# A change to a kernel

A Trainium2 kernel in raw Bass. Each change is traced through the code before it is run; then its result is given, and at the end why.

## The inputs

From the reference program:

~~~python
kernel_name = 'mk_gnn_resnorm_d4_gnn_r64_3a9c32'
~~~

The reference program's inputs, by name, type and shape:

~~~text
x: float32 [100000, 32]
src: int32 [25000]
dst: int32 [25000]
edge_type_86: int32 [25000]
edge_weight: float32 [25000]
L1_gnn_w: float32 [4, 32, 32]
L1_gnn_fc_w: float32 [1, 64]
L1_gnn_fc_b: float32 [1]
L1_gnn_bias: float32 [32]
L2_gnn_weight: float32 [16, 32, 32]
L2_gnn_w_comp: float32 [86, 16]
L2_gnn_self_loop_weight: float32 [32, 32]
L2_gnn_A1_w: float32 [32, 32]
L2_gnn_A1_b: float32 [32]
L2_gnn_A2_w: float32 [32, 32]
L2_gnn_A2_b: float32 [32]
L2_gnn_rel_emb: float32 [86, 32]
~~~

## The kernel

This version passes the check below. Parts that the changes do not touch are left out, as marked.

~~~python
from contextlib import ExitStack, contextmanager
import concourse.bass as bass
from concourse import mybir
ALU = mybir.AluOpType
ACT = mybir.ActivationFunctionType
AX = mybir.AxisListType
F32 = mybir.dt.float32
F16 = mybir.dt.float16
BF16 = mybir.dt.bfloat16
I32 = mybir.dt.int32
P = 128
BIG = 1.0e30
EPS = 1e-5
class Steps:
    def __init__(self, eng, sem, trips=None):
        self.eng, self.sem, self.n, self.off, self.trips, self.dyn = eng, sem, 0, None, trips, 0
    def plus(self, a, b):
        return b if a is None else a + b
    def do(self, ins):
        ins.then_inc(self.sem, 1)
        self.n += 1
    def wait(self, behind=0):
        v = self.off
        if self.dyn:
            v = self.plus(v, self.trips * self.dyn)
        self.eng.wait_ge(self.sem, self.plus(v, self.n - behind))
    def seq(self, ins):
        self.do(ins)
        self.wait()
    @contextmanager
    def loop(self, count, per, dyn=0):
        start, dstart, outer = self.n, self.dyn, self.off
        with self.eng.Fori(0, count) as i:
            self.off = self.plus(outer, i * per if not dyn else i * self.trips * dyn + i * per)
            yield i
            assert (self.n - start, self.dyn - dstart) == (per, dyn), f"a round has {self.n - start}, {self.dyn - dstart}"
            self.off = outer
        self.n, self.dyn = start + per * count, dstart + dyn * count
# ... lines 39 to 47 left out
def gnn_resnorm(nc, x, src, dst, etype, eweight, w1, fc_w, fc_b, bias1, w2, w_comp, w_self, A1w, A1b, A2w, A2b,
                rel_emb, out):
    N, D = x.shape
    E = src.shape[0]
    T = -(-E // P)
# ... lines 53 to 57 left out
    NB_COL = 256
    NA_CH = -(-(N + 1) // (NB_COL * P))
    HB_COL = 512
    HA_CH = -(-(N + 1) // (HB_COL * P))
    NT_ROWS = HA_CH * P * HB_COL
    CU = 4
    CW = 200
    LW = CW + 2 * CU
    TW = D + 4
    ZERO_DMAS = 10
    ZROW = P * CW
    U = 14
    ROUNDS = T // (2 * U)
    LAND = 16 * U
    RW = 48
    ROW1 = 40
    K_STEPS = 10
    ALPHA = 0.1
# ... lines 76 to 79 left out
    CR = NROWS // CH
# ... lines 81 to 84 left out
    with ctx:
        sb = lambda name, shape, dt=F32: ctx.enter_context(nc.sbuf_tensor(name, shape, dt))
        sem = lambda name: ctx.enter_context(nc.semaphore(name))
        nt_d = nc.dram_tensor("node_table", (NT_ROWS, 4), F32).ap()
        agg_d = nc.dram_tensor("appnp_table", (ZROW + 1, D), F32).ap()
        att_d = nc.dram_tensor("attention_table", (ZROW + 1, D), F32).ap()
        rgcn_d = nc.dram_tensor("rgcn_table", (ZROW + 1, D), F32).ap()
        full_d = nc.dram_tensor("sums_by_edge", (ZROW + 1, TW), F32).ap()
        list_d = [nc.dram_tensor("sums_by_list0", (ZROW + 1, TW), F32).ap(),
                  nc.dram_tensor("sums_by_list1", (ZROW + 1, D), F32).ap()]
# ... lines 95 to 98 left out
        bank = [ctx.enter_context(nc.psum_tensor(f"bank{i}", [P, 512], F32)) for i in range(8)]
        XS = sb("XS", [P, T * D])
        XD, YW, SW = sb("XD", [P, T * D]), sb("YW", [P, CW * D]), sb("SW", [P, CW * D])
        Y, S = YW[:, 0:T * D], SW[:, 0:T * D]
        RB = sb("RB", [P, T * RW])
        RC0 = 2 * U
        v3 = lambda t, w=D: t.rearrange("p (t d) -> p t d", d=w)
        XS3, XD3, Y3, S3 = v3(XS[:, :]), v3(XD[:, :]), v3(Y[:, :]), v3(S[:, :])
        ROWS = RB[:, 0:T * ROW1]
        ROWS3 = v3(ROWS, ROW1)
        ring = sb("ring", [P, 2, U * ROW1])
# ... lines 110 to 113 left out
        ew = e_f("ew")
        srcf, dstf = e_f("srcf"), e_f("dstf")
        rows0 = sb("rows0", [P, LW], I32)
# ... lines 117 to 120 left out
        osi, odi = xsi, xdi
# ... lines 122 to 124 left out
        dmask, dfirst, dend = e_f("dmask"), e_f("dfirst"), e_f("dend")
# ... lines 126 to 166 left out
        cring = sb("cring", [P, 2, CU * TW])
        l0x, aidx = sb("l0x", [P, 2 * LW], I32), sb("aidx", [P, 2, 2 * CU], I32)
        l0x4 = l0x[:, :].rearrange("p (m k c) -> p m k c", k=2, c=CU)
        cidx = sb("cidx", [P, 2, CU], I32)
# ... lines 171 to 179 left out
        trips_i = [sb(f"trips{v}", [P, 1], I32) for v in range(2)]
# ... lines 181 to 217 left out
        car = sb("car", [P, D])
        tl = sb("tl", [P, D])
        RC = 2 * U
        sq_y, sq_s = YW[:, CR * D:CR * D + 2 * RC * D], RB[:, 0:2 * RC * D]
# ... lines 222 to 239 left out
        s_land = [[sem(f"landed{f}{h}") for h in range(2)] for f in range(2)]
        s_tick = [sem(f"tick_{e}") for e in ("pool", "act", "dve", "pe", "sp")]
# ... lines 242 to 263 left out
        s_tab = sem("table_tile_ready")
# ... lines 265 to 278 left out
        s_lslot = [sem(f"list{v}_slot_ready") for v in range(2)]
        s_lland = [[sem(f"list{v}_landed{h}") for h in range(2)] for v in range(2)]
        s_lst = [sem(f"list{v}_steps") for v in range(2)]
        s_trips = [sem(f"trips{v}_ready") for v in range(2)]
        s_ltab = [sem(f"list{v}_sums_ready") for v in range(2)]
# ... lines 284 to 289 stand in the diff
        s_attl = sem("attention_by_edge_loaded")
        s_actgo, s_val0 = sem("list0_ready_for_act"), sem("list0_values_copied")
        s_full = sem("sums_by_edge_ready")
        s_fullw = sem("sums_by_edge_written")
# ... lines 294 to 309 left out
        NODE_STEPS = 14
# ... lines 311 to 319 left out
        PASS_X_SRC, PASS_NT_SRC, PASS_X_DST, PASS_ROW, PASS_ATT_SRC, PASS_OUT_DST = range(6)
        def family(n):
            return (0, n) if n < PASS_ROW else (1, n - PASS_ROW)
# ... lines 323 to 330 left out
        def list_dma(pool, v, n, a, b, w, table, scatter=False):
            with pool.Fori(0, n) as i:
                for h in range(2):
                    pool.wait_ge(s_lslot[v], i * 2 + (list_slot_count(a, b, n) + h))
                    pool.sem_inc(s_tick[0], 1)
                    for j in range(CU):
                        off = bass.IndirectOffsetOnAxis(ap=cidx[:, h, j:j + 1], axis=0)
                        row = cring[:, h, j * w:(j + 1) * w]
                        if scatter:
                            pool.indirect_dma_start(out=table, out_offset=off, in_=row, in_offset=None,
                                                    bounds_check=EP - 1, oob_is_err=False).then_inc(s_lland[v][h], 16)
                        else:
                            pool.indirect_dma_start(out=row, out_offset=None, in_=table,
                                                    in_offset=off).then_inc(s_lland[v][h], 16)
        def ring_row(h, j, w):
            return ring[:, h, j * w:(j + 1) * w]
        def dma_pass(pool, n, w, table, scatter=False, limit=None, k=0, f=None):
            f = family(n)[0] if f is None else f
            with pool.Fori(0, ROUNDS) as i:
                for h in range(2):
                    pool.wait_ge(s_slot, i * 2 + k * (2 * ROUNDS) + slot_count(n, 0, h))
                    pool.sem_inc(s_tick[0], 1)
                    for j in range(U):
# ... lines 354 to 357 left out
                        else:
                            pool.indirect_dma_start(out=ring_row(h, j, w), out_offset=None, in_=table,
                                                    in_offset=off).then_inc(s_land[f][h], 16)
        def ring_pass(eng, tick, n, fill, take, k=0, f=None):
            f = family(n)[0] if f is None else f
            for h in range(2):
                fill(0, h).then_inc(s_slot, 1)
            with eng.Fori(0, ROUNDS - 1) as i:
                for h in range(2):
# ... lines 367 to 369 left out
                    fill(i + 1, h).then_inc(s_slot, 1)
            for h in range(2):
                eng.wait_ge(s_land[f][h], k * (LAND * ROUNDS) + land_count(n, ROUNDS - 1))
                eng.sem_inc(tick, 1)
                take(ROUNDS - 1, h).then_inc(s_actp, 1)
# ... lines 375 to 391 left out
        def _(sp):
# ... lines 393 to 423 left out
            for tab in list_d:
                flat = tab[0:ZROW, :].rearrange("(p j) w -> p (j w)", p=P)
                width = CW * tab.shape[1]
                for at_ in range(0, width, width // 2):
                    sp.dma_start(flat[:, at_:at_ + width // 2], RB[:, 0:width // 2]).then_inc(s_expzw, 16)
# ... lines 429 to 435 left out
            def node_store(c, b=0):
                sp.wait_ge(s_nok, c + 1)
                sp.sem_inc(s_tick[4], 1)
                sp.dma_start(node_rows(out, c), nxs[b][0:NODE_P, :]).then_inc(s_nout, 16)
            def node_stored(c):
                sp.wait_ge(s_nout, c * 16 + 16)
                sp.sem_inc(s_tick[4], 1)
            def node_chunk(c):
# ... lines 444 to 450 left out
            def write_table(tab, n, k=0):
                sp.wait_ge(s_tab, k + n)
                sp.sem_inc(s_tick[4], 1)
                sp.dma_start(dense(tab, D), S[:, :]).then_inc(s_tabw, 16)
# ... lines 455 to 457 left out
            def write_list(v, n, tile, w, k=0):
                sp.wait_ge(s_ltab[v], k + 1)
                sp.sem_inc(s_tick[4], 1)
                rw = 2 * CU * w
                with sp.Fori(0, n) as i:
                    sp.dma_start(wide(list_d[v], w, CW)[:, bass.ds(i * rw, rw)],
                                 tile[:, bass.ds(i * rw, rw)]).then_inc(s_ltabw[v], 16)
            sp.wait_ge(s_trips[0], 1)
            n0 = sp.value_load(trips_i[0][0:1, 0:1], min_val=1, max_val=CW // (2 * CU))
# ... lines 467 to 475 left out
            sp.dma_start(Y, dense(exp_d, D)).then_inc(s_expl, 16)
# ... lines 477 to 488 left out
            for h in range(2):
                sp.wait_ge(s_aput[h], n0 * (16 * CU))
                sp.sem_inc(s_tick[4], 1)
            sp.dma_start(S[:, :], dense(attd_d, D)).then_inc(s_attl, 16)
# ... lines 493 to 497 left out
        def _(pool):
# ... lines 499 to 507 left out
            pool.affine_select(out=up[:, :], in_=up[:, :], compare_op=ALU.is_gt, fill=0.0, base=0,
                               pattern=[[1, P]], channel_multiplier=-1).then_inc(s_const, 1)
            pool.affine_select(out=low[:, :], in_=low[:, :], compare_op=ALU.is_gt, fill=0.0, base=0,
# ... lines 511 to 526 left out
            n0 = pool.value_load(trips_i[0][0:1, 0:1], min_val=1, max_val=CW // (2 * CU))
            pool.wait_ge(s_fullw, 16)
            list_dma(pool, 0, n0, 0, 0, TW, full_d[:, :])
            pool.wait_ge(s_payw, 16)
            pool.wait_ge(s_trips[1], 1)
            n1 = pool.value_load(trips_i[1][0:1, 0:1], min_val=1, max_val=CW // (2 * CU))
            list_dma(pool, 1, n1, 0, 0, 4, pay_d[:, :])
            pool.wait_ge(s_ltabw[0], n0 * 16)
            pool.sem_inc(s_tick[0], 1)
            list_dma(pool, 1, n1, 1, 1, TW, list_d[0][:, :])
            with pool.Fori(0, K_STEPS - 4) as k:
                pool.wait_ge(s_ltabw[1], k * n1 * 16 + n1 * 16)
                pool.sem_inc(s_tick[0], 1)
                list_dma(pool, 1, n1, k + 2, k + 2, D, list_d[1][:, :])
            pool.wait_ge(s_ltabw[1], n1 * (16 * (K_STEPS - 3)))
# ... lines 542 to 549 stand in the diff
                    if not first:
                        pool.wait_ge(s_aput[h], i * (16 * CU))
                        pool.sem_inc(s_tick[0], 1)
                    pool.tensor_copy(out=aidx[:, h, :], in_=l0x[:, bass.ds(i * (4 * CU) + h * (2 * CU), 2 * CU)]
                                     ).then_inc(s_aidx, 1)
                    pool.wait_ge(s_aidx, i * 2 + (h + 1))
                    pool.sem_inc(s_tick[0], 1)
                    for j in range(CU):
                        pool.indirect_dma_start(out=ring_row(h, j, D), out_offset=None, in_=att_d[:, :],
                                                in_offset=bass.IndirectOffsetOnAxis(ap=aidx[:, h, j:j + 1], axis=0)
                                                ).then_inc(s_aget[h], 16)
                for h in range(2):
                    pool.wait_ge(s_aget[h], i * (16 * CU) + 16 * CU)
                    pool.sem_inc(s_tick[0], 1)
                    for j in range(CU):
                        pool.indirect_dma_start(out=attd_d[:, :], out_offset=bass.IndirectOffsetOnAxis(
                            ap=aidx[:, h, CU + j:CU + j + 1], axis=0), in_=ring_row(h, j, D), in_offset=None,
# ... lines 567 to 569 left out
            with pool.Fori(1, n0) as i:
                att_trip(i)
            for h in range(2):
                pool.wait_ge(s_aput[h], n0 * (16 * CU))
                pool.sem_inc(s_tick[0], 1)
            dma_pass(pool, PASS_ATT_SRC, D, att_d[:, :])
            def out_src_slot(n, b):
                pool.wait_ge(s_oslot, n + 1)
                pool.sem_inc(s_tick[0], 1)
                for t in range(U):
                    pool.indirect_dma_start(out=out[:, :], out_offset=bass.IndirectOffsetOnAxis(
                        ap=oidx[:, b, t:t + 1], axis=0), in_=oring[b][:, t * D:(t + 1) * D], in_offset=None,
                        bounds_check=N - 1, oob_is_err=False).then_inc(s_oland[b], 16)
            pool.wait_ge(s_nout, 16 * CH)
            with pool.Fori(0, ROUNDS) as k:
# ... lines 585 to 591 stand in the diff
            for h in range(2):
                pool.wait_ge(s_land[1][h], land_count(PASS_OUT_DST, ROUNDS - 1))
        def bc3(ap, n):
            return ap.unsqueeze(2).to_broadcast([ap.shape[0], ap.shape[1], n])
        def mid(ap, n):
            return ap.unsqueeze(1).to_broadcast([ap.shape[0], n, ap.shape[1]])
        @block.vector
        def _(dve):
            st = Steps(dve, s_dve)
            tick = s_tick[2]
# ... lines 602 to 605 left out
            st.do(V.memset(ew[:, :], 0.0))
# ... lines 607 to 708 left out
            def rank_batch(i, b, last=False):
# ... lines 710 to 713 left out
                at_ = 0
# ... lines 715 to 740 left out
            def stepped_ring_pass(n, fill, take, per, round_work=None, extra=0, last_work=None, between=None,
                                  before_fill=None, next_fill=None, filled=False, landed=None):
                f = family(n)[0]
                if before_fill and not filled:
                    before_fill(0)
                if not filled:
                    for h in range(2):
                        fill(0, h).then_inc(s_slot, 1)
                if between:
                    between()
                with st.loop(ROUNDS - 1, 2 * per + extra) as i:
                    if before_fill:
                        before_fill(i + 1)
                    for h in range(2):
                        dve.wait_ge(s_land[f][h], i * LAND + land_count(n, 0))
                        dve.sem_inc(tick, 1)
                        take(i, h)
                        fill(i + 1, h).then_inc(s_slot, 1)
                    if round_work:
                        round_work(i)
                for h in range(2):
                    dve.wait_ge(s_land[f][h], land_count(n, ROUNDS - 1))
                    dve.sem_inc(tick, 1)
                    take(ROUNDS - 1, h)
                    if next_fill:
                        next_fill(0, h).then_inc(s_slot, 1)
                if landed:
                    landed()
                if last_work:
                    last_work(ROUNDS - 1)
# ... lines 771 to 774 left out
            def copy_take(dest, w=D):
                def take(i, h):
                    st.do(V.tensor_scalar(cols(dest, i, h, w), slot(h, w), 0.0, None, ALU.add))
                    st.wait()
                    dve.sem_inc(tick, 1)
# ... lines 780 to 816 left out
            def carries():
                dve.sem_inc(s_tail, 1)
                ncarry[0] += 1
                dve.wait_ge(s_carry, ncarry[0])
# ... lines 821 to 875 left out
            def chunk(t, i, w=D):
                return t[:, bass.ds(i * (RC * w), RC * w)].rearrange("p (t d) -> p t d", d=w)
            cols2 = lambda t, i: t[:, bass.ds(i * RC, RC)]
            def norm_chunk(tiles, i, ratio=None, sq_area=sq_y):
                k = len(tiles)
                part = lambda t, m: t[:, m * RC:(m + 1) * RC]
                sq = lambda m: sq_area[:, m * RC * D:(m + 1) * RC * D].rearrange("p (t d) -> p t d", d=D)
                dve.sem_inc(tick, 1)
                for m, t in enumerate(tiles):
                    st.do(V.tensor_reduce(part(roots, m), chunk(t, i), AX.X, ALU.add))
                st.wait()
                dve.sem_inc(tick, 1)
                st.seq(V.tensor_scalar(roots[:, 0:k * RC], roots[:, 0:k * RC], 1.0 / D, None, ALU.mult))
                for m, t in enumerate(tiles):
                    st.do(V.tensor_tensor(chunk(t, i), chunk(t, i), bc3(part(roots, m), D), ALU.subtract))
                st.wait()
                for m, t in enumerate(tiles):
                    st.do(V.tensor_tensor(sq(m), chunk(t, i), chunk(t, i), ALU.mult))
                st.wait()
                dve.sem_inc(tick, 1)
                for m, t in enumerate(tiles):
                    st.do(V.tensor_reduce(part(roots, m), sq(m), AX.X, ALU.add))
                st.wait()
                if ratio is not None:
                    st.seq(V.tensor_copy(vs[:, :], part(roots, 0)))
                root()
                if ratio is not None:
                    st.seq(V.tensor_copy(rs[:, :], part(roots, 0)))
                st.seq(V.reciprocal(roots[:, 0:k * RC], roots[:, 0:k * RC]))
                for m, t in enumerate(tiles):
                    st.do(V.tensor_tensor(chunk(t, i), chunk(t, i), bc3(part(roots, m), D), ALU.mult))
                st.wait()
                if ratio is not None:
                    st.seq(V.tensor_copy(part(roots, 0), vs[:, :]))
                    root()
                    st.seq(V.reciprocal(part(roots, 0), part(roots, 0)))
                    st.seq(V.tensor_tensor(cols2(ratio, i), part(roots, 0), rs[:, :], ALU.mult))
            def logits_chunk(t, k, i):
                shape = [P, RC, NH, D]
                lp = lp_s.rearrange("p (t h d) -> p t h d", h=NH, d=D)
                u = u_all[:, k * NH * D:(k + 1) * NH * D].rearrange("p (h d) -> p h d", h=NH)
                st.seq(V.tensor_tensor(lp, chunk(t, i).unsqueeze(2).to_broadcast(shape),
                                       u.unsqueeze(1).to_broadcast(shape), ALU.mult))
                dve.sem_inc(tick, 1)
                z = chunk((z4t, e4t)[k], i, NH)
# ... lines 921 to 933 left out
                    st.seq(V.tensor_reduce(out_, prod[:, 0:P], AX.X, ALU.max))
            CS = [None, None]
            def list_trips(v, act, n):
                st.seq(V.tensor_reduce(tl[:, 0:1], act[:, 0:n], AX.X, ALU.add))
                column_max(car[:, 0:1])
                st.seq(V.tensor_scalar(trips_i[v][:, :], car[:, 0:1], float(2 * CU - 1), None, ALU.add))
                st.seq(V.tensor_scalar(trips_i[v][:, :], trips_i[v][:, :], 3, None, ALU.logical_shift_right))
                st.seq(V.tensor_scalar(trips_i[v][:, :], trips_i[v][:, :], 1, None, ALU.max))
                dve.sem_inc(s_trips[v], 1)
                trips = dve.value_load(trips_i[v][0:1, 0:1], min_val=1, max_val=CW // (2 * CU))
                CS[v] = Steps(dve, s_lst[v], trips)
                return CS[v]
            def make_list(v, act, n, to_row, stride):
                cs = list_trips(v, act, n)
                st.do(V.memset(lkey, 0.0))
# ... lines 949 to 951 left out
                with cs.trip_loop(3) as i:
# ... lines 953 to 956 left out
                    cs.seq(V.tensor_scalar(lval[:, bass.ds(i * 8, 8)], m8[:, :], 0.0, None, ALU.add))
# ... lines 958 to 963 left out
            def shift_list(act, payload, none):
# ... lines 965 to 968 left out
                over = lambda ap: ap.unsqueeze(2).to_broadcast([P, ap.shape[1], 4])
                st.seq(V.tensor_tensor_scan(c, ones[:, 0:1].to_broadcast([P, T]), act, 0.0, ALU.mult, ALU.add))
# ... lines 971 to 1016 left out
            def list_gather(v, cs, m, idx, take, per, between=None):
                n = cs.trips
                fill = lambda i, h: V.tensor_scalar(
                    cidx[:, h, :], idx[:, h * CU:(h + 1) * CU] if isinstance(i, int) else
                    idx[:, bass.ds(i * (2 * CU) + h * CU, CU)], 0.0, None, ALU.add)
                for h in range(2):
                    fill(0, h).then_inc(s_lslot[v], 1)
                if between:
                    between()
                with cs.trip_loop(2 * per) as i:
                    for h in range(2):
                        dve.wait_ge(s_lland[v][h], i * (16 * CU) + (16 * CU) + n_times(n, m, 16 * CU))
                        dve.sem_inc(tick, 1)
                        take(i, h)
                        fill(i + 1, h).then_inc(s_lslot[v], 1)
                dve.wait_ge(s_lslot[v], n_times(n, m, 2) + n * 2 + m * 2 + 2)
                dve.sem_inc(tick, 1)
            def list_scatter(v, cs, a, b, fill):
                n = cs.trips
                with dve.Fori(0, n) as i:
                    for h in range(2):
                        fill(i, h)
                        V.tensor_scalar(cidx[:, h, :], lidx[:, bass.ds(i * (2 * CU) + h * CU, CU)], 0.0, None,
                                        ALU.add).then_inc(s_lslot[v], 1)
                    for h in range(2):
                        dve.wait_ge(s_lland[v][h], n * (16 * CU * a) + i * (16 * CU) + 16 * CU)
# ... lines 1043 to 1045 left out
            def pay_take(v, cs):
                def take(i, h):
                    cs.seq(V.tensor_scalar(chunk4(PAY[v], i, h, 4), cring[:, h, 0:CU * 4].rearrange(
                        "p (j w) -> p j w", w=4), 0.0, None, ALU.add))
                    dve.sem_inc(tick, 1)
# ... lines 1051 to 1062 left out
            def row_take(v, cs, w, z, zw, total, first, times=None):
                pay3 = lambda i, h: chunk4(PAY[v], i, h, 4)[:, :, 1]
                r = lambda h: cring[:, h, 0:CU * w].rearrange("p (j w) -> p j w", w=w)
                def take(i, h):
                    cs.seq(V.tensor_tensor(y4[:, :, :], r(h)[:, :, 0:D], pay3(i, h).unsqueeze(2).to_broadcast(
                        [P, CU, D]), ALU.mult))
                    dve.sem_inc(tick, 1)
                    if z is not None:
                        for j in range(CU):
                            cs.seq(V.scalar_tensor_tensor(
                                out=zr[:, j + 1, :], in0=zr[:, j, :],
                                scalar=lmask[:, bass.ds(i * (2 * CU) + h * CU + j, 1)], in1=y4[:, j, :],
                                op0=ALU.mult, op1=ALU.add))
                            dve.sem_inc(tick, 1)
                        cs.do(V.tensor_scalar(chunk4(z, i, h, zw)[:, :, 0:D], zr[:, 1:CU + 1, :], 0.0, None, ALU.add))
                        cs.do(V.tensor_scalar(zr[:, 0, :], zr[:, CU, :], 0.0, None, ALU.add))
                    if w == TW:
                        cs.do(V.tensor_scalar(lnext[:, bass.ds(i * (2 * CU) + h * CU, CU)], r(h)[:, :, D], 0.0, None,
                                              ALU.add))
                    t = chunk4(total, i, h, D)
                    if first:
                        cs.do(V.tensor_scalar(t, y4[:, :, :], 0.0, None, ALU.add))
                    elif times:
                        cs.do(V.scalar_tensor_tensor(out=t, in0=y4[:, :, :], scalar=times, in1=t, op0=ALU.mult,
                                                     op1=ALU.add))
                    else:
                        cs.do(V.tensor_tensor(t, t, y4[:, :, :], ALU.add))
                    cs.wait()
                    dve.sem_inc(tick, 1)
# ... lines 1092 to 1177 left out
            trips0 = cs.trips
# ... lines 1179 to 1246 left out
            for k in range(K_STEPS - 4):
                st.seq(V.memset(zr[:, :, :], 0.0))
                list_gather(1, cs, k + 2, lidx2, row_take(1, cs, D, SW, D, YW, False), 8,
# ... lines 1250 to 1253 left out
            list_gather(1, cs, K_STEPS - 2, lidx2, row_take(1, cs, D, None, D, YW, False, float(K_STEPS)), 2)
            list_scatter(1, cs, K_STEPS - 1, K_STEPS - 1, fill0)
            dve.sem_inc(s_exp, 1)
            with st.loop(ROUNDS, 3) as i:
                first_parts(i)
            dve.wait_ge(s_expl, 16)
            st.seq(V.tensor_tensor(Y, Y, RB[:, 0:T * D], ALU.add))
            segment_sums(Y3, S3, D, dmask, dfirst)
            dve.sem_inc(s_tab, 1)
            def node_chunk(n, b=0):
                x3, q3, m = v3(nxs[b])[0:NODE_P], nsq3[0:NODE_P], [nr1[0:NODE_P, :]]
                wide = lambda t: t.unsqueeze(2).to_broadcast([NODE_P, CR, D])
# ... lines 1266 to 1277 left out
                st.seq(V.tensor_reduce(m[0], q3, AX.X, ALU.add))
                root()
                st.seq(V.reciprocal(m[0], m[0]))
                st.do(V.tensor_tensor(x3, x3, wide(m[0]), ALU.mult))
# ... lines 1282 to 1290 stand in the diff
                st.seq(V.tensor_copy(u_all[:, :], bank[6][:, 0:2 * NH * D]))
                st.seq(V.reciprocal(t2[:, :], t3[:, :]))
                st.seq(V.tensor_tensor(c1[:, :], c1[:, :], t2[:, :], ALU.mult))
                st.seq(V.tensor_tensor(c1[:, :], c1[:, :], act0[:, :], ALU.mult))
                dve.wait_ge(s_sro, 2)
                st.seq(V.reciprocal(c3[:, :], c3[:, :]))
                st.seq(V.tensor_scalar(c3[:, :], c3[:, :], 1.0 - ALPHA, None, ALU.mult))
                dve.wait_ge(s_tabw, 16)
                spread_back(S3, D, dend, dstf)
                st.seq(V.tensor_tensor(S3, S3, bc3(c3[:, :], D), ALU.mult))
            def row_logits(i):
                logits_chunk(XD, 1, i)
                z, e = chunk(z4t, i, NH), chunk(e4t, i, NH)
                st.seq(V.scalar_tensor_tensor(out=z, in0=z, scalar=b_fcb[:, 0:1], in1=e, op0=ALU.add, op1=ALU.add))
                st.seq(V.scalar_tensor_tensor(out=z, in0=z, scalar=0.2, in1=z, op0=ALU.mult, op1=ALU.max))
            def row_fill(i, h):
                r = ring[:, h, 0:U * ROW1].rearrange("p (t d) -> p t d", d=ROW1)
                V.tensor_scalar(r[:, :, 0:D], cols(XD, i, h, D).rearrange("p (t d) -> p t d", d=D), 0.0, None, ALU.add)
                V.tensor_scalar(r[:, :, D:D + NH], cols(z4t, i, h, NH).rearrange("p (t d) -> p t d", d=NH), 0.0, None,
                                ALU.add)
                V.tensor_scalar(r[:, :, D + NH:D + NH + 1], cols(srcf, i, h).unsqueeze(2), 0.0, None, ALU.add)
                V.tensor_scalar(r[:, :, D + NH + 1:ROW1], cols(srcf, i, h).unsqueeze(2).to_broadcast([P, U, 3]), 0.0,
                                None, ALU.mult)
                return V.tensor_scalar(ridx[:, h, :], cols(posi, i, h), 0.0, None, ALU.add)
            def first_rows():
                row_logits(0)
# ... lines 1317 to 1326 stand in the diff
            x1_chunk(0)
            first_rows()
# ... lines 1329 to 1335 stand in the diff
            st.seq(V.tensor_scalar(ks[:, :], ksrc, 0.0, None, ALU.add))
            segments(ks, smask, sfirst, scar, sbak, neg=sneg, n=5)
            segment_ends(smask, scar, send)
            st.seq(V.tensor_scalar(t1[:, :], smask[:, :], 1.0, BIG, ALU.subtract, ALU.mult))
# ... lines 1340 to 1343 left out
            st.seq(V.tensor_scalar(tl[:, 0:NH], e43[:, T - 1, :], 0.0, None, ALU.add))
# ... lines 1345 to 1348 left out
            st.seq(V.tensor_reduce(car[:, 0:NH], prod[:, :].rearrange("p (h m) -> p h m", h=NH), AX.X, ALU.max))
            st.seq(V.tensor_scalar(t1[:, :], sfirst[:, :], 1.0, BIG, ALU.subtract, ALU.mult))
            for h in range(NH):
                st.do(V.scalar_tensor_tensor(out=e43[:, :, h], in0=t1[:, :], scalar=car[:, h:h + 1], in1=e43[:, :, h],
# ... lines 1353 to 1364 left out
            weighted = (prods[:, 0, :], prods[:, 1, :], S[:, 0:GT * NH * D])
            def head_sum(g, j):
                dve.sem_inc(tick, 1)
                st.do(V.tensor_reduce(Y[:, bass.ds(g * (GT * D), GT * D)].rearrange("p (t o) -> p t o", o=D),
                                      weighted[j % 3].rearrange("p (t o h) -> p t o h", h=NH, o=D), AX.X, ALU.add))
            with st.loop(ROUNDS, 2 * RG) as i:
# ... lines 1371 to 1386 left out
            dve.sem_inc(s_tab, 1)
            def add_take(dest):
                def take(i, h):
                    st.do(V.tensor_tensor(cols(dest, i, h, D), cols(dest, i, h, D), slot(h), ALU.add))
                    st.wait()
                    dve.sem_inc(tick, 1)
# ... lines 1393 to 1428 left out
            def relation_groups(i):
# ... lines 1430 to 1433 left out
                for j in range(RG):
# ... lines 1435 to 1469 left out
                    st.do(V.tensor_scalar(t1[:, bass.ds(g * GT, GT)], sc4[:, :], 1.0 / D ** 0.5, 0.0, ALU.mult, ALU.max))
# ... lines 1471 to 1481 left out
            with st.loop(ROUNDS, 1 + 13 * RG) as i:
                relation_groups(i)
            dve.wait_ge(s_self, NG + 2)
            st.do(V.memset(tl[:, 0:1], 0.0))
            st.wait()
            dve.sem_inc(s_ei, 1)
            dve.wait_ge(s_eo, 2)
            st.seq(V.tensor_tensor(Y3, Y3, bc3(t1[:, :], D), ALU.mult))
            segment_sums(Y3, Y3, D, dmask, dfirst)
# ... lines 1491 to 1521 stand in the diff
                def fill(i, h):
                    V.tensor_scalar(slot(h), cols(rows, i, h, D), 0.0, None, ALU.add)
                    return V.tensor_scalar(ridx[:, h, :], cols(idx, i, h), 0.0, None, ALU.add)
                return fill
            def out_dst(i):
                part = prods[:, :, :].rearrange("p a b -> p (a b)")[:, 0:RC * D].rearrange("p (t d) -> p t d", d=D)
                st.seq(V.tensor_tensor(part, cols2(dfirst, i).unsqueeze(2).to_broadcast([P, RC, D]),
                                       mid(car[:, :], RC), ALU.mult))
                st.seq(V.tensor_tensor(chunk(S, i), chunk(S, i), part, ALU.add))
# ... lines 1531 to 1538 stand in the diff
            tick = s_tick[1]
            def act_pass(n, idx, dest, w):
                ring_pass(act, tick, n,
                          lambda i, h: A.activation(ridx[:, h, :], cols(idx, i, h), ACT.Copy),
                          lambda i, h: A.activation(cols(dest, i, h, w), ring[:, h, 0:U * w], ACT.Copy))
            act.wait_ge(s_ids, 1)
            act_pass(PASS_X_SRC, xsi, XS, D)
            def copy_transposed(i, b):
                act.wait_ge(s_ohT, i + 1)
                act.sem_inc(tick, 1)
                for k in range(2):
                    last = A.activation(ohaT[b][:, 2 * k:2 * k + 2, :].rearrange("p j n -> p (j n)"),
                                        bank[2 + k][:, :].bitcast(F16), ACT.Copy)
                last.then_inc(s_ohTc, 1)
            copy_transposed(0, 0)
            with act.Fori(0, NG // 2) as k:
                for b in range(2):
# ... lines 1556 to 1558 left out
                    for m in range(2):
                        last = A.activation(rhi[1 - b][:, 2 * m:2 * m + 2, :].rearrange("p c n -> p (c n)"),
                                            bank[m][:, :], ACT.Copy)
                    last.then_inc(s_rhi, 1)
                    copy_transposed(i + 1, 1 - b)
            act.wait_ge(s_sri, 1)
            A.activation(t1[:, :], t1[:, :], ACT.Sqrt)
            A.activation(t2[:, :], t2[:, :], ACT.Sqrt).then_inc(s_sro, 1)
            def list_cols(t, i, h, w):
                return t[:, bass.ds(i * (2 * CU * w) + h * (CU * w), CU * w)]
            act.wait_ge(s_actgo, 1)
            n0 = act.value_load(trips_i[0][0:1, 0:1], min_val=1, max_val=CW // (2 * CU))
# ... lines 1571 to 1588 stand in the diff
            def take_roots(kinds, count, after=None):
                nonlocal n_roots
                with act.Fori(0, count) as k:
                    for m, kind in enumerate(kinds):
                        act.wait_ge(s_ri, k * len(kinds) + (n_roots + m + 1))
                        act.sem_inc(tick, 1)
                        A.activation(roots[:, :], roots[:, :], ACT.Sqrt, scale=ROOTS[kind][0] / D,
                                     bias=eps_t[kind][:, 0:1]).then_inc(s_dve, 1)
                    if after:
# ... lines 1598 to 1606 stand in the diff
            def stage(k, t3_, g, j):
                act.wait_ge(s_xtp[k], free(g, j))
                act.sem_inc(tick, 1)
                if k == 1:
                    A.activation(xs16[:, j % 2, :].rearrange("p (t r m) -> p t r m", r=2, m=2 * D),
                                 S.bitcast(F16)[:, bass.ds(g * (GT * 2 * D), GT * 2 * D)].rearrange(
                                     "p (t m) -> p t m", m=2 * D).unsqueeze(2).to_broadcast([P, GT, 2, 2 * D]), ACT.Copy)
                A.activation(xg[:, j % 2, :].rearrange("p (t d) -> p t d", d=D), edges_g(t3_, g),
                             ACT.Copy).then_inc(s_stg[k], 1)
            act.wait_ge(s_ei, 1)
            A.activation(z4t[:, :], z4t[:, :], ACT.Exp).then_inc(s_eo, 1)
# ... lines 1618 to 1620 left out
            def attention_group(g, j, last):
                if not last:
# ... lines 1623 to 1626 left out
                A.activation(xt[:, j % 2, :], bank[j % 2][:, 0:P], ACT.Copy).then_inc(s_xtc[0], 1)
            groups(act, attention_group)
            def relation_row(g):
                act.wait_ge(s_ret, g + 1)
                act.sem_inc(tick, 1)
                A.activation(off16[:, :], bank[0][:, 0:256].bitcast(F16), ACT.Abs, bias=pneg[:, 0:1]).then_inc(s_rab, 1)
                act.wait_ge(s_rab, g + 1)
                act.sem_inc(tick, 1)
                A.activation(ohr[:, :], off16[:, :], ACT.Relu, scale=-1.0, bias=1.0).then_inc(s_roh, 1)
                act.wait_ge(s_rmm, g + 1)
                act.sem_inc(tick, 1)
                A.activation(RB[:, bass.ds(g * (GT * RW), GT * RW)], bank[1][:, 0:GT * RW], ACT.Copy).then_inc(s_rcp, 1)
# ... lines 1639 to 1645 left out
            for kind, n in (w for work in ATT_WORK for w in work):
                kinds = {"spread": (), "dst": ("norm",), "src": ("norm", "all"), "node": node_kinds}[kind]
                if kinds:
                    take_roots(kinds, 1)
# ... lines 1650 to 1657 left out
            def relation_group(g, j, last):
                b = j % 2
                if not last:
# ... lines 1661 to 1664 left out
                A.activation(x16[:, b, :], bank[4 + b][:, 0:256].bitcast(F16), ACT.Copy)
                A.activation(xt[:, b, :], bank[4 + b][:, 256:256 + P], ACT.Copy).then_inc(s_xtc[1], 1)
                act.wait_ge(s_xyu, done(g))
                act.sem_inc(tick, 1)
                A.activation(S[:, bass.ds(g * (GT * D), GT * D)].rearrange("p (t o) -> p t o", t=GT),
                             bank[6 + b][:, 0:256].rearrange("p (t o) -> p t o", t=GT)[:, :, D:2 * D],
                             ACT.Copy).then_inc(s_self, 1)
            def out_src_fill(slot_, b):
                for t in range(U):
                    A.activation(oring[b][:, t * D:(t + 1) * D], XS[:, bass.ds(slot_ * (U * D) + t * D, D)], ACT.Copy,
                                 scale=rr[:, bass.ds(slot_ * U + t, 1)])
                A.activation(oidx[:, b, :], osi[:, bass.ds(slot_ * U, U)], ACT.Copy).then_inc(s_oslot, 1)
# ... lines 1677 to 1679 left out
                    act.sem_inc(tick, 1)
                    out_src_fill(i * 2 + (2 + b), b)
            for b in range(2):
                out_src_fill(b, b)
# ... lines 1684 to 1692 stand in the diff
            tick = s_tick[3]
            pe.wait_ge(s_cst2, 1)
            for c in range(2 * HA_CH):
                last = M.matmul(bank[c][:, :], ident_h[:, :], zh[:, :], start=True, stop=False)
            last.then_inc(s_ohu, 4)
            with pe.Fori(0, NG) as i:
                for j in range(4):
                    pe.wait_ge(s_oh, i * 4 + j + 1)
                    pe.sem_inc(tick, 1)
                    for c in range(HA_CH):
                        M.matmul(bank[c][:, :], ohb[:, j, c * P:(c + 1) * P], oha[:, j, :], start=False, stop=False)
                        last = M.matmul(bank[HA_CH + c][:, :], ohb2[:, j, c * P:(c + 1) * P], oha2[:, j, :], start=False,
                                        stop=False)
                    last.then_inc(s_ohu, 1)
            for c in range(2 * HA_CH):
                last = M.matmul(bank[c][:, :], ident_h[:, :], zh[:, :], start=False, stop=True)
            last.then_inc(s_hist, 1)
# ... lines 1710 to 1714 left out
            for b in range(2):
                last = M.matmul(bank[b][:, :], ident_h[:, :], zh[:, :], start=True, stop=True, skip_group_check=True)
            chunk = lambda c: bank[c // 2][:, (c % 2) * NB_COL:(c % 2 + 1) * NB_COL]
            def rank_transposes(i, b):
                pe.wait_ge(s_oh, i + (T + 1))
                pe.wait_ge(s_eq, i + (1 if isinstance(i, int) else 0))
                pe.sem_inc(tick, 1)
                for j in range(4):
                    for c in range(NA_CH):
                        n = (j % 2) * AW + c * P
                        last = M.transpose(bank[2 + j // 2][:, :].bitcast(F16)[:, n:n + P],
                                           ohas[b][:, j, c * P:(c + 1) * P], ident_h[:, :])
                last.then_inc(s_ohT, 1)
                for j in range(4):
                    last = M.transpose(bank[4 + 3 * b][:, j * P:(j + 1) * P],
                                       kcol[:, b, j:j + 1].to_broadcast([P, P]), ident[:, :])
                last.then_inc(s_kt, 1)
            def rank_counts(i, b):
                pe.wait_ge(s_rc, i + 1)
                pe.sem_inc(tick, 1)
                for j in range(4):
                    for c in range(NA_CH):
                        last = M.matmul(chunk(c), ohas[b][:, j, c * P:(c + 1) * P], ohbs[b][:, j, :], start=False,
                                        stop=j == 3, skip_group_check=True)
                last.then_inc(s_ru, 1)
# ... lines 1740 to 1742 left out
                for j in range(4):
                    g = bank[5 + j // 2][:, (j % 2) * NB_COL:(j % 2 + 1) * NB_COL]
                    for c in range(NA_CH):
                        for m, part in enumerate((rhi, rlo)):
                            last = M.matmul(g, ohaT[b][:, j, c * P:(c + 1) * P], part[b][:, c, :],
                                            start=c == 0 and m == 0, stop=c == NA_CH - 1 and m == 1)
                last.then_inc(s_g, 1)
# ... lines 1750 to 1755 left out
            def key_rows(n):
                pe.wait_ge(s_trw, n)
                M.transpose(bank[4][:, 0:P], tl[:, 0:1].to_broadcast([P, P]), ident[:, :])
                M.transpose(bank[5][:, 0:P], tl[:, 1:2].to_broadcast([P, P]), ident[:, :]).then_inc(s_tr, 1)
            n_carry = 0
            def carry(link, width):
# ... lines 1762 to 1764 left out
                M.matmul(bank[7][:, 0:width], link[:, :], tl[:, 0:width], start=True, stop=True).then_inc(s_carry, 1)
            def column_row(n):
                pe.wait_ge(s_trw, n)
                M.transpose(bank[4][:, 0:P], tl[:, 0:1].to_broadcast([P, P]), ident[:, :]).then_inc(s_tr, 1)
# ... lines 1769 to 1778 left out
            with pe.Fori(0, K_STEPS - 4) as k:
                pe.wait_ge(s_tail, k + (n_carry + 1))
                pe.sem_inc(tick, 1)
                M.matmul(bank[7][:, 0:D], dcar[:, :], tl[:, :], start=True, stop=True).then_inc(s_carry, 1)
# ... lines 1783 to 1789 left out
            for h in range(NH):
                last = M.transpose(bank[4][:, h * P:(h + 1) * P], tl[:, h:h + 1].to_broadcast([P, P]), ident[:, :])
            last.then_inc(s_tr, 1)
# ... lines 1793 to 1814 left out
            def relation_row(g):
                pe.wait_ge(s_rcp, g + 1)
                pe.sem_inc(tick, 1)
                for c in range(GT):
                    last = M.transpose(bank[0][:, 0:256].bitcast(F16)[:, c * P:(c + 1) * P],
                                       ety16[:, bass.ds(g * GT + c, 1)].to_broadcast([P, P]), ident_h[:, :])
                last.then_inc(s_ret, 1)
                pe.wait_ge(s_roh, g + 1)
                pe.sem_inc(tick, 1)
                for c in range(GT):
                    for k in range(3):
                        last = M.matmul(bank[1][:, c * RW:(c + 1) * RW], ohr[:, c * P:(c + 1) * P], rel3[:, k, :],
                                        start=k == 0, stop=k == 2)
                last.then_inc(s_rmm, 1)
# ... lines 1829 to 1886 left out
~~~

## The check

Each version is built for the chip and then run in the instruction-level simulator with its race detector on. The run must end, and the outputs must be finite and agree with the reference within bounds. A version can fail by a data race, a semaphore race, a deadlock, NaN or inf, wrong values, a read of memory that it has not written, or a refusal by the build. The simulator fills memory that was never written with NaN and refuses most reads of bytes that still belong to an earlier tile.

## Change 1, to the kernel above

~~~diff
--- before.py
+++ after.py
@@ -284,6 +284,7 @@
         s_ltabw = [sem(f"list{v}_sums_written") for v in range(2)]
         s_pay, s_payw = sem("payload_ready"), sem("payload_written")
         s_oslot, s_oland = sem("out_src_slot_ready"), [sem(f"out_src_written{b}") for b in range(2)]
+        s_fst, s_fget = sem("list_rows_staged"), [sem(f"list_rows_landed{h}") for h in range(2)]
         s_aidx = sem("attention_list_indices_ready")
         s_aget = [sem(f"attention_list_rows_landed{h}") for h in range(2)]
         s_aput = [sem(f"attention_by_edge_written{h}") for h in range(2)]
@@ -542,8 +543,33 @@
             pool.sem_inc(s_tick[0], 1)
             list_dma(pool, 1, n1, K_STEPS - 2, K_STEPS - 2, D, list_d[1][:, :])
             list_dma(pool, 1, n1, K_STEPS - 1, K_STEPS - 1, D, exp_d[:, :], scatter=True)
+            def fetch_list(k, table):
+                width = 2 * CU * D
+                get0, step0 = (n0 * (16 * CU), n0 * 4) if k else (0, 0)
+                def take(h, at_, landed):
+                    pool.wait_ge(s_fget[h], landed)
+                    pool.sem_inc(s_tick[0], 1)
+                    pool.tensor_copy(out=YW[:, bass.ds(at_, CU * D)], in_=ring[:, h, 0:CU * D]).then_inc(s_fst, 1)
+                def issue(h, i, staged):
+                    pool.tensor_copy(out=aidx[:, h, 0:CU], in_=rows0[:, bass.ds(i * (2 * CU) + h * CU, CU)]
+                                     ).then_inc(s_fst, 1)
+                    pool.wait_ge(s_fst, staged)
+                    pool.sem_inc(s_tick[0], 1)
+                    for j in range(CU):
+                        pool.indirect_dma_start(out=ring_row(h, j, D), out_offset=None, in_=table,
+                                                in_offset=bass.IndirectOffsetOnAxis(ap=aidx[:, h, j:j + 1], axis=0)
+                                                ).then_inc(s_fget[h], 16)
+                plus = lambda a, b: a + b if k else b
+                for h in range(2):
+                    issue(h, 0, plus(step0, h + 1))
+                with pool.Fori(1, n0) as i:
+                    for h in range(2):
+                        take(h, i * width + (h * CU * D - width), plus(get0, i * (16 * CU)))
+                        issue(h, i, plus(step0, i * 4 + 2 * h))
+                for h in range(2):
+                    take(h, n0 * width + (h * CU * D - width), n0 * (16 * CU * (k + 1)))
             pool.wait_ge(s_tabw, 16)
-            list_dma(pool, 0, n0, 1, 1, D, agg_d[:, :])
+            fetch_list(0, agg_d[:, :])
             dma_pass(pool, PASS_ROW, ROW1, row_d[:, :], scatter=True)
             def att_trip(i, first=False):
                 for h in range(2):
@@ -585,7 +611,7 @@
                 for b in range(2):
                     out_src_slot(k * 2 + b, b)
             pool.wait_ge(s_tabw, 48)
-            list_dma(pool, 0, n0, 2, 2, D, rgcn_d[:, :])
+            fetch_list(1, rgcn_d[:, :])
             dma_pass(pool, PASS_OUT_DST, D, out[:, :], scatter=True, limit=N - 1)
             for b in range(2):
                 pool.wait_ge(s_oland[b], 16 * U * ROUNDS)
@@ -1282,9 +1308,7 @@
                 st.wait()
                 dve.sem_inc(s_nok, 1)
             def x1_chunk(i):
-                st.seq(V.scalar_tensor_tensor(out=chunk(XD, i), in0=chunk(XD, i), scalar=1 + ALPHA, in1=chunk(S, i),
-                                              op0=ALU.mult, op1=ALU.add))
-                norm_chunk((XS, XD), i)
+                norm_chunk((XS,), i, sq_area=sq_s)
                 logits_chunk(XS, 0, i)
             def spread_sums():
                 dve.wait_ge(s_mm, 1)
@@ -1317,10 +1341,14 @@
                 for h in range(2):
                     row_fill(0, h).then_inc(s_slot, 1)
             def listed_rows(m):
-                dve.wait_ge(s_lslot[0], trips0 * (2 * m + 2) + (2 * m + 2))
+                dve.wait_ge(s_fst, trips0 * (4 * m))
                 dve.sem_inc(tick, 1)
                 expand(Y3)
             spread_sums()
+            with st.loop(ROUNDS, 1 + 8) as i:
+                st.seq(V.scalar_tensor_tensor(out=chunk(XD, i), in0=chunk(XD, i), scalar=1 + ALPHA, in1=chunk(S, i),
+                                              op0=ALU.mult, op1=ALU.add))
+                norm_chunk((XD,), i, sq_area=sq_s)
             listed_rows(1)
             st.seq(V.tensor_tensor(Y3, Y3, bc3(c1[:, :], D), ALU.mult))
             st.seq(V.scalar_tensor_tensor(out=XS[:, :], in0=XS[:, :], scalar=1 + ALPHA, in1=Y, op0=ALU.mult, op1=ALU.add))
@@ -1329,7 +1357,7 @@
             def next_rows(i):
                 x1_chunk(i)
                 row_logits(i)
-            stepped_ring_pass(PASS_ROW, row_fill, lambda i, h: None, 0, node_chunk, NODE_STEPS + 4 + 1 + 13 + 2, node_chunk,
+            stepped_ring_pass(PASS_ROW, row_fill, lambda i, h: None, 0, node_chunk, NODE_STEPS + 4 + 8 + 2, node_chunk,
                               before_fill=next_rows, filled=True, landed=lambda: dve.sem_inc(s_sct, 1))
             dve.wait_ge(s_row, 16)
             ksrc = ROWS3[:, :, D + NH]
@@ -1491,31 +1519,25 @@
             st.seq(V.tensor_tensor(S[:, :], S[:, :], Y[:, :], ALU.add))
             st.seq(V.tensor_scalar(S[:, :], S[:, :], 0.0, None, ALU.max))
             dve.sem_inc(s_tab, 1)
-            def x3_chunk(i, last=False):
-                st.seq(V.tensor_tensor(chunk(XD, i), chunk(XD, i), chunk(S, i), ALU.add))
-                norm_chunk((XS,) if last else (XS, XD), i, sq_area=sq_s)
-                st.seq(V.tensor_tensor(chunk(Y, i), chunk(XS, i), cols2(ew, i).unsqueeze(2).to_broadcast([P, RC, D]),
-                                       ALU.mult))
-                y, sm = chunk(Y, i), chunk(S, i)
-                mask = cols2(dmask, i)
-                st.seq(V.scalar_tensor_tensor(out=y[:, 0, :], in0=tl[:, :], scalar=mask[:, 0:1], in1=y[:, 0, :],
-                                              op0=ALU.mult, op1=ALU.add))
-                for d in range(D):
-                    st.do(V.tensor_tensor_scan(sm[:, :, d], mask, y[:, :, d], 0.0, ALU.mult, ALU.add))
-                st.wait()
-                dve.sem_inc(tick, 1)
-                st.seq(V.tensor_scalar(tl[:, :], sm[:, RC - 1, :], 0.0, None, ALU.add))
             def table_read():
                 dve.wait_ge(s_oslot, 2 * ROUNDS)
                 dve.wait_ge(s_tabw, 48)
-                st.seq(V.memset(tl[:, :], 0.0))
             table_read()
+            with st.loop(ROUNDS, 1 + 8) as i:
+                st.seq(V.tensor_tensor(chunk(XD, i), chunk(XD, i), chunk(S, i), ALU.add))
+                norm_chunk((XD,), i, sq_area=sq_s)
             listed_rows(2)
             st.seq(V.tensor_tensor(Y3, Y3, bc3(act0[:, :], D), ALU.mult))
             st.seq(V.tensor_tensor(XS[:, :], XS[:, :], Y, ALU.add))
-            with st.loop(ROUNDS - 1, 2 + 13 + 2 + D) as i:
-                x3_chunk(i)
-            x3_chunk(ROUNDS - 1, last=True)
+            with st.loop(ROUNDS, 8) as i:
+                norm_chunk((XS,), i, sq_area=sq_s)
+            st.seq(V.tensor_tensor(Y3, XS3, bc3(ew[:, :], D), ALU.mult))
+            for d in range(D):
+                st.do(V.tensor_tensor_scan(S3[:, :, d], dmask[:, :], Y3[:, :, d], 0.0, ALU.mult, ALU.add))
+            st.wait()
+            st.seq(V.tensor_scalar(tl[:, :], S3[:, T - 1, :], 0.0, None, ALU.add))
+            carries()
+            st.seq(V.tensor_copy(car[:, :], bank[7][:, 0:D]))
             carries()
             st.seq(V.tensor_copy(car[:, :], bank[7][:, 0:D]))
             def out_fill(rows, idx):
@@ -1531,8 +1553,7 @@
                 st.seq(V.scalar_tensor_tensor(out=chunk(XD, i), in0=chunk(XD, i), scalar=2.0, in1=chunk(S, i),
                                               op0=ALU.mult, op1=ALU.add))
                 norm_chunk((XD,), i, sq_area=sq_s)
-            stepped_ring_pass(PASS_OUT_DST, out_fill(XD, odi), lambda i, h: None, 0, extra=11, before_fill=out_dst,
-                              between=lambda: norm_chunk((XD,), ROUNDS - 1, sq_area=sq_s))
+            stepped_ring_pass(PASS_OUT_DST, out_fill(XD, odi), lambda i, h: None, 0, extra=11, before_fill=out_dst)
         @block.scalar
         def _(act):
             A = nc.scalar
@@ -1571,18 +1592,6 @@
             act.wait_ge(s_ltabw[0], n0 * 16)
             act.sem_inc(tick, 1)
             A.activation(RB[:, 0:T * D], YW[:, 0:T * D], ACT.Copy).then_inc(s_val0, 1)
-            def act_list_pass(m):
-                def fill(i, h):
-                    at_ = slice(h * CU, h * CU + CU) if isinstance(i, int) else bass.ds(i * (2 * CU) + h * CU, CU)
-                    A.activation(cidx[:, h, :], rows0[:, at_], ACT.Copy).then_inc(s_lslot[0], 1)
-                for h in range(2):
-                    fill(0, h)
-                with act.Fori(0, n0) as i:
-                    for h in range(2):
-                        act.wait_ge(s_lland[0][h], n0 * (16 * CU * m) + i * (16 * CU) + 16 * CU)
-                        act.sem_inc(tick, 1)
-                        A.activation(list_cols(YW, i, h, D), cring[:, h, 0:CU * D], ACT.Copy)
-                        fill(i + 1, h)
             act.wait_ge(s_sri, 2)
             A.activation(c3[:, :], c3[:, :], ACT.Sqrt).then_inc(s_sro, 1)
             n_roots = 0
@@ -1598,9 +1607,7 @@
                         after(k)
                 n_roots += count * len(kinds)
             node_kinds = ("first", "all")
-            act.wait_ge(s_tab, 1)
-            act_list_pass(1)
-            take_roots(("norm",), 1)
+            take_roots(("norm",), ROUNDS + 1)
             take_roots(("norm", *node_kinds), ROUNDS - 1)
             take_roots(node_kinds, 1)
             edges_g = lambda t3_, g: t3_[:, bass.ds(g * GT, GT), 0:D]
@@ -1684,9 +1691,7 @@
             groups(act, relation_group, out_src_round)
             act.wait_ge(s_ei, 2)
             A.activation(t1[:, :], t1[:, :], ACT.Tanh).then_inc(s_eo, 1)
-            act.wait_ge(s_tab, 3)
-            act_list_pass(2)
-            take_roots(("norm",), 2 * ROUNDS + 1)
+            take_roots(("norm",), 3 * ROUNDS)
         @block.tensor
         def _(pe):
             M = nc.tensor
~~~

### Trace

1. Hunks in order.
- Line 284: new semaphores `s_fst` and `s_fget[0..1]`.
- Line 542: Pool gets `fetch_list(k, table)`, using `aidx`, `rows0`, `ring` and `YW`. It replaces `list_dma(pool, 0, n0, 1, 1, ...)`.
- Line 585: the same replacement for `rgcn_d`.
- Line 1282: `x1_chunk` normalises only XS, with scratch `sq_s` (RB).
- Line 1317: `listed_rows` waits on `s_fst`; a new XD loop stands before it.
- Line 1329: the round's step count becomes `NODE_STEPS + 4 + 8 + 2`.
- Line 1491: `x3_chunk` is replaced by whole-tile work, with new calls of `carries()`.
- Line 1531: `between=` is dropped.
- Lines 1571, 1598, 1684: ACT loses `act_list_pass`, and its `take_roots` counts change.
- No hunk touches the tensor engine's block.

2. Does the `s_fst` count agree with its waits? With k = 0, each `issue` adds 1 and waits for 1, then 2. Trip i = 1: take gives 3, issue gives 4, wait `i * 4 + 2 * h` = 4; then 5, 6, wait 6. Trip 2 waits for 8 and 10. After trip n0-1 the total is 4·n0 - 2, and the last two takes make it 4·n0. `listed_rows(1)` waits for `trips0 * 4`. With k = 1, `step0` = 4·n0 and the end is 8·n0, which is `trips0 * 8`. Every wait asks for the total issued so far, so none can be met early.

3. `s_fget[h]`: each issue adds CU·16. Trip i's take waits for `get0` + i·16·CU, its predecessor's full sum, and the final take waits for n0·16·CU·(k+1). The next issue on that h starts only after the take, so increments of two trips never mix. The Trainium skill's DMA page requires the full sum before data counts as landed; these waits ask for it.

4. Is `ring` or `aidx` overwritten while still read? `issue` waits for `s_fst`, which includes the preceding take's copy out of `ring[:, h]`. The same wait makes the `aidx` copy complete before the indirect DMA reads it, which the GPSIMD page asks for where one core's work feeds another. The old reader of `aidx[:, h]` has landed by the take's wait. Before k = 1, `pool.wait_ge(s_aput[h], n0 * (16 * CU))` has retired the attention use. After the fetch, DVE writes `ring` only after `listed_rows`, in `first_rows` and `stepped_ring_pass`. Each operand is SBUF, so Pool may touch it.

5. Does YW collide? Pool starts after `s_tabw` 16, so after DVE's first `s_tab` increment, which follows `segment_sums(Y3, S3, ...)`. Between that and `listed_rows(1)` DVE runs `spread_sums` on S, c1 and c3, and the XD loop with `sq_s`, which lies in RB. For k = 1, `s_tabw` 48 follows `S + Y`, and the XD loop again uses `sq_s`. The last column reached is n0·2·CU·D, at most CW·D, YW's width. No printed concurrent access touches YW.

6. RB as scratch: in the first phase RB's list values are consumed by `Y + RB` before `s_tab`. The rows are loaded into RB by a left-out SP line, and DVE signals with `s_sct` in `landed`, after the last `x1_chunk`. That keeps scratch and rows apart.

7. Step counts. `norm_chunk` with one tile: 1 + 1 + 1 + 1 + 1, root 1, reciprocal 1, multiply 1 = 8; with two tiles 13. The new loops state `1 + 8` and `8`. The row pass drops 1 + 13 and adds 8. They agree.

8. Root counts. ACT's `ROUNDS + 1` matches the XD loop plus `x1_chunk(0)`. Then per round comes norm, first, all, for ROUNDS - 1 rounds, and the node kinds once more. At the end: XD loop ROUNDS, XS loop ROUNDS, `out_dst` called for 0 and for i + 1, another ROUNDS. That is `3 * ROUNDS`. The counts match.

9. The first root now follows a one-tile norm. `part(roots, 0)` fills RC columns, yet ACT takes the root of `roots[:, :]`. The second half was previously filled by the two-tile norm. Whether it was written earlier depends on left-out lines (the allocation of `roots` and the memsets), so this remains open.

10. The mathematics of the final stretch: XD and XS get the same update and norm. `Y = XS * ew`, a scan over all T with `dmask`, and `tl` takes the last column. The old form carried `tl` between chunks and multiplied it by the mask, so a full scan starting at 0 gives the same running sums.

11. `carries()` now. The old text after the x3 loop had one call: `carries()` followed by `st.seq(V.tensor_copy(car[:, :], bank[7][:, 0:D]))`, which remain as context. The hunk adds another pair in front. Did a removed line hold a call that this replaces? The removed lines are `x3_chunk`, the memset of `tl` and its loop; none calls `carries`. `segment_sums`, `expand` and `listed_rows` are called as often as before. So DVE makes exactly one call more.

12. Who answers it? `carries` does `dve.sem_inc(s_tail, 1)`, `ncarry[0] += 1`, `dve.wait_ge(s_carry, ncarry[0])`. The increments of `s_carry` come from PE's `carry(link, width)` and the K_STEPS loop, each one matmul with `.then_inc(s_carry, 1)`. If the old run had C carry exchanges, its last wait needed `s_carry` = C. PE's program is unchanged.

13. Could PE have had a spare answer? The K_STEPS loop shows the pattern `pe.wait_ge(s_tail, k + (n_carry + 1))` before the matmul; `carry`'s own opening lines are left out. A spare `carry` with such a wait would have left the old run waiting on a tail that never came, and that run ended. So PE supplies C. The first of the new pair consumes answer number C; the second raises `s_tail` to C + 1 and waits for `s_carry` ≥ C + 1. PE has no matmul left for it.

14. Consequence: DVE stops before `stepped_ring_pass(PASS_OUT_DST, ...)`. Pool's `dma_pass` for PASS_OUT_DST waits on `s_slot` for ever, and ACT's last ROUNDS roots wait on `s_ri`. Nothing breaks the wait.

15. Weighing: the Pool fetch, its semaphores, the step counts and the root counts close. The unwritten half of `roots` is possible but rests on unseen lines. The extra carry exchange without a PE partner holds on every schedule. Forecast: the run should hang at the second `carries()`.

Verdict before the run: it deadlocks (chance of passing: 5 in 100).

### Result

The version deadlocked.

~~~text
DeadlockException: Deadlock detected!
simulate(): machine quiescent with 9 timeline(s) still parked — deadlock:
  The program has branches, so an instruction said to be still to come may never run.
  Core 0: DVE is stuck at I-8636 (TensorCopy, kernel.py:1542): carries_ready (Sem140) is 20 and must be >= 21. Everything found on this core that adds to it has run; PE I-11500 (Matmult, kernel.py:1770) is the last in program order.
  Core 0: PL is stuck at I-1677 (EventSemaphore, just before kernel.py:357): ring_slot_ready (Sem109) is 70 and must be >= 71. DVE I-8665 (TensorScalarPtr, kernel.py:1546) would add 1, but comes 17 instructions after I-8636, where DVE is stuck; 3 more instructions would add to it.
  Core 0: PE is stuck at I-11509 (EventSemaphore, just after kernel.py:1770): barrier_Pool_Activation_PE_DVE_SP_release (Sem97) is 0 and must be >= 1. PL I-11516 (EventSemaphore) would add 4, but comes 66 instructions after I-1677, where PL is stuck.
  Core 0: ACT is stuck at I-10392 (EventSemaphore, just before kernel.py:1604): root_wanted (Sem145) is 89 and must be >= 90. DVE I-8657 (EventSemaphore, just before kernel.py:930) would add 1, but comes 12 instructions after I-8636, where DVE is stuck; 1 more instruction would add to it.
~~~

## Trying a fix

Steps 11 to 13 found this: DVE's `TensorCopy` I-8636 holds the second `carries()` wait, `carries_ready` is 20 and needs 21, and PE I-11500 was the last to add. The repair drops the added `carries()` and copy, since one exchange served before.

~~~diff
--- before.py
+++ after.py
@@ -1539,6 +1539,4 @@
             carries()
             st.seq(V.tensor_copy(car[:, :], bank[7][:, 0:D]))
-            carries()
-            st.seq(V.tensor_copy(car[:, :], bank[7][:, 0:D]))
             def out_fill(rows, idx):
                 def fill(i, h):
~~~

One `carries()` then takes answer 20, `car` receives the carry of the full scan's `tl`, and the output pass can raise the remaining slots and roots. The round count of 11 and ACT's `3 * ROUNDS` still agree with the code. The output pass has not yet run, so a wrong value or a race there could still show, as could a mismatch of the outputs; the printed arithmetic gives no sign of one. Chance of passing: 84 in 100.

The patched version passed the check.

The run confirms that one exchange is enough: the output pass, which DVE never reached in the first run, ends with values inside the bounds and no race reported. It was not run on a chip. The patch cures the fault by taking out the surplus exchange. It adds no order and gives up no overlap and no other part of the change: the Pool fetches, the single-tile norms and the full scan stay.

## Why change 1 failed

A wait for n needs increments that add up to n, and `carries()` raises its own target by 1 at each call, so each call on DVE needs an answering matmul of its own on PE. The rule comes from the code. Before the change there was a single exchange after the x3 work, and PE's answers were enough. A chip would be harmed too: the Trainium skill's page on debugging hangs lists an unsatisfiable semaphore wait as a usual kernel-level cause.

The trace in hindsight. The forecast was right, by the true cause. Steps 11 to 13 decided it.

Step 1 is false in "new calls of `carries()`": the hunk adds one call. Step 11 counts it correctly.

Step 13 inferred that PE had no spare answer without seeing the opening lines of `carry`; the run bears it out. Step 14's stops of Pool and ACT are also confirmed.

Step 9's doubt over the second half of `roots` rested on left-out lines. The one-tile norms are in the patched version too, and it passed, so no unwritten read was found there. What first writes that half is not printed.

To carry over. When a change adds or duplicates a call that trades semaphores with another engine, count the calls against that engine's answers, above all when the diff leaves that engine's block untouched.
